# A change to a kernel

A Trainium2 kernel in raw Bass. Each change is traced through the code before it is run; then its result is given, and at the end why.

## The inputs

From the reference program:

~~~python
kernel_name = 'mk_xattn_ffn_d1_seqx_r2_6a9774'
~~~

The reference program's inputs, by name, type and shape:

~~~text
x: float32 [8, 512, 2048]
ctx_4096: float32 [8, 512, 2048]
L0_ffn_gate: float32 [8, 16]
L0_ffn_kernel: float32 [2048, 2048]
L0_ffn_bias: float32 [2048]
L0_ffn_lora_A: float32 [16, 32, 2048]
L0_ffn_lora_B: float32 [16, 2048, 32]
L0_ffn_lora_A_shared: float32 [32, 2048]
L0_ffn_lora_B_shared: float32 [2048, 32]
~~~

## The kernel

This version passes the check below. Parts that the changes do not touch are left out, as marked.

~~~python
from contextlib import ExitStack
import concourse.bass as bass
import numpy as np
from concourse import mybir
FP32 = mybir.dt.float32
FP16 = mybir.dt.float16
F32R = mybir.dt.float32r
U32 = mybir.dt.uint32
ALU = mybir.AluOpType
ACT = mybir.ActivationFunctionType
AXX = mybir.AxisListType.X
P = 128
B, L, D = 8, 512, 2048
TT = L // P
GC = 512
GPB = D // GC
NG = B * GPB
CT = GC // P
HALF = L // 2
TOPK = int(2 * np.log(L))
NT = B * TT
KT = D // P
# ... lines 23 to 27 left out
TSCALE = 2.0 ** 10
QSCALE = 2.0 ** 9
HSCALE = 1024.0
AXSCALE = 2.0 ** -21
ER, EI, OR, OI = range(4)
TURN = (2, 3, 0, 1)
# ... lines 34 to 37 left out
    even = 2 * np.pi * n * f / HALF
    odd = 2 * np.pi * n * (2 * f + 1) / L
# ... lines 40 to 51 left out
        return np.ascontiguousarray(a.reshape(2, P, 4, P).transpose(1, 0, 2, 3), dtype=dt)
# ... lines 53 to 55 left out
def ahead(b, g, k):
    c = (g + k) // GPB
    return (b + c if c else b), (g + k) % GPB
def piece(b, g, h):
    return 2 * GPB * b + 2 * g + h - GPB * B
def later(b, i):
    return not (isinstance(b, int) and b == 0 and i == 0)
def build(nc, x, ctx, gateT, w, bias, lora_a, lora_bT, lora_as, lora_bsT, fwd_tab, inv_tab, eye, rank_sel, nyq_mask, fwd_pair, out):
# ... lines 64 to 73 left out
    with ExitStack() as outer:
# ... lines 75 to 89 left out
        ps = outer.enter_context(nc.psum_tensor("ps", [P, 8, 512], FP32))
# ... lines 91 to 94 left out
        nyq = sb("nyq", [P, 1], FP32, mid)
# ... lines 96 to 113 left out
        with ExitStack() as st:
# ... lines 115 to 152 left out
            with nc.Block() as block:
# ... lines 154 to 203 left out
                def _(pe):
# ... lines 205 to 216 left out
                    for i in range(8):
                        if i >= 4:
                            pe.wait_ge(s_bt_out, i - 3)
                        for k in range(NLT):
                            last = nc.tensor.matmul(ps[:, 4 + i % 4, :],
# ... lines 222 to 226 left out
                def _(dve):
# ... lines 228 to 239 left out
                    for t in range(2 * TT):
                        dve.wait_ge(s_xs[t % TT], 16 * (t // TT + 1))
                        for c in range(TT):
                            last = nc.vector.bn_stats(bn[:, t, 6 * c:6 * c + 6], xs[:, t % TT, c * 512:(c + 1) * 512])
                        last.then_inc(s_xs_used, 1)
                    dve.wait_ge(s_xs_used, 2 * TT)
                    for t in range(2 * TT):
                        last = nc.vector.bn_aggr(mv[:, t, :], bn[:, t, :])
# ... lines 248 to 273 left out
        with ExitStack() as st:
# ... lines 275 to 282 left out
            spe = sb("spe", [P, 2, 2, 3, GC], FP32, st)
            spo = sb("spo", [P, 2, 2, 2, GC], FP32, st)
            mr = sb("mr", [P, 4, GC], FP32, st)
            mi = sb("mi", [P, 4, GC], FP32, st)
            mhr = sb("mhr", [P, 2, GC], FP32, st)
            mhi = sb("mhi", [P, 2, GC], FP32, st)
            cp = sb("cp", [P, 4, GC], FP32, st)
            op = sb("op", [P, 2, 4, GC], FP32, st)
            eo = sb("eo", [P, CT, L], FP32, st)
            cr = sb("cr", [P, CT, L], FP32, st)
            wd = sb("wd", [P, CT, L], FP32, st)
# ... lines 294 to 300 left out
            wsum = sb("wsum", [P, KT], FP32, st)
            wtop = sb("wtop", [P, 4], FP32, st)
# ... lines 303 to 315 left out
            s_wst = sem("s_wst", st)
# ... lines 317 to 334 left out
            cprod = sem("cprod", st)
            cp_sum = sem("cp_sum", st)
            cp_turn = sem("cp_turn", st)
            corr_spec = sem("corr_spec", st)
            corr_out = sem("corr_out", st)
# ... lines 340 to 345 left out
            exp_ok = sem("exp_ok", st)
# ... lines 347 to 351 left out
            w_spec = sem("w_spec", st)
            oprod = sem("oprod", st)
            pair_sum = sem("pair_sum", st)
            op_sum = sem("op_sum", st)
            hi_sum = sem("hi_sum", st)
# ... lines 357 to 362 left out
            wx_used = sem("wx_used", st)
            top_ok = sem("top_ok", st)
            topall_ok = sem("topall_ok", st)
            scale_ok = sem("scale_ok", st)
            wch_ok = sem("wch_ok", st)
            wcl_ok = sem("wcl_ok", st)
            with nc.Block() as block:
                @block.sync
                def _(sp):
# ... lines 372 to 383 left out
                    def load_weights(b, g, h):
                        sp.dma_start(wc[:, :], w_b[b - B // 2, g, :, h * (D // 2):(h + 1) * (D // 2)]).then_inc(s_wc, 16)
                    def store_weights(b, g, h):
                        m = piece(b, g, h)
                        sp.wait_ge(wch_ok, m + 1)
                        sp.wait_ge(wcl_ok, m + 1)
                        half_cols = slice(h * (D // 2), (h + 1) * (D // 2))
                        sp.dma_start(w_pair_b[0, b - B // 2, g, :, half_cols], wch[:, :]).then_inc(s_wst, 16)
                        sp.dma_start(w_pair_b[1, b - B // 2, g, :, half_cols], wcl).then_inc(s_wst, 16)
                    def step(b, g, more, lead, far, last, rows, convert):
                        n = GPB * b + g
                        if far:
                            load_row(*ahead(b, g, 3))
                            load_query(*ahead(b, g, 3))
                        if not convert:
                            sp.wait_ge(row_used, n + 1)
                            sp.dma_start(xrow[:, :], w_t[n]).then_inc(s_wx, 16)
                        elif rows:
                            sp.wait_ge(row_used, n + 1)
                            nb, nt = ahead(b, g, 1)
                            sp.dma_start(xrow[:, :], x_g[nb + 2, :, nt, :]).then_inc(s_xrow, 16)
                        if convert:
                            store_weights(b, g, 0)
                            sp.wait_ge(s_wst, 32 * piece(b, g, 0) + 32)
                            load_weights(b, g, 1)
                        if not last:
                            load_context(*ahead(b, g, 4))
                        if not convert:
# ... lines 412 to 427 stand in the diff
                    sp.wait_ge(a_spec, 4)
                    load_ctx(sp, 0, 2)
# ... lines 430 to 435 left out
                    with sp.Fori(1, B // 2) as b:
                        for g in range(GPB):
                            step(b, g, True, True, True, False, True, False)
                    load_weights(B // 2, 0, 0)
# ... lines 440 to 450 left out
                def _(pool):
# ... lines 452 to 458 left out
                    def rest_of_u(b, g):
                        m, k = GPB * b + g, g % 2
                        for i, h in enumerate((1, 0)):
                            pool.wait_ge(u_hi, 2 * m + i + 1)
                            nc.gpsimd.tensor_tensor(cgl[:, k, 2 * h:2 * h + 2, :], cg[:, k, 2 * h:2 * h + 2, :], uh[:, 2 * h:2 * h + 2, :],
                                                    ALU.subtract).then_inc(u_lo, 1)
                    def fold_q(b, g):
                        m, k = GPB * b + g, g % 2
                        if later(b, g):
                            pool.wait_ge(q_lo, 2 * m)
                        pool.wait_ge(q_norm, 4 * m + 4)
                        nc.gpsimd.tensor_tensor(qa[:, :, :], xg[:, k, 0:2, :], xg[:, k, 2:4, :], ALU.add).then_inc(q_fold, 1)
                        nc.gpsimd.tensor_tensor(xg[:, k, 0:2, :], xg[:, k, 0:2, :], xg[:, k, 2:4, :], ALU.subtract).then_inc(q_fold, 1)
                    def rest_of_q(b, g):
                        m, k = GPB * b + g, g % 2
                        pool.wait_ge(q_fold, 2 * m + 2)
                        for h, src in enumerate((qa[:, :, :], xg[:, k, 0:2, :])):
                            pool.wait_ge(q_hi, 2 * m + h + 1)
                            nc.gpsimd.tensor_tensor(ql[k][:, 2 * h:2 * h + 2, :], src, qh[:, 2 * h:2 * h + 2, :], ALU.subtract).then_inc(q_lo, 1)
                    def corr_sums(b, g):
                        m = GPB * b + g
# ... lines 480 to 501 stand in the diff
                                nc.gpsimd.tensor_tensor(op[:, 1, i, :], mhi[:, 0, :], mhi[:, 1, :], ALU.subtract).then_inc(op_sum, 1)
                    def next_rows(b):
# ... lines 504 to 507 left out
                        nc.gpsimd.tensor_tensor(nbn[:, :], nm1[:, :], rsn[:, :], ALU.mult).then_inc(rsn_ok, 1)
                    def step(b, g, more, lead, far, rows):
                        if more:
                            fold_q(*ahead(b, g, 2))
                        if lead:
                            corr_sums(*ahead(b, g, 1))
                        out_sums(b, g)
                        if far:
                            subtract_row(*ahead(b, g, 3))
                        if rows and g == GPB - 1:
                            next_rows(b)
                        if more:
                            rest_of_q(*ahead(b, g, 2))
                        if far:
                            rest_of_u(*ahead(b, g, 3))
# ... lines 523 to 549 left out
                def _(act):
                    def normalise(b, g):
# ... lines 552 to 559 left out
                        for t in range(TT):
                            nc.scalar.activation(xg[:, k, t, :], xg[:, k, t, :], ACT.Identity,
                                                 bias=nbb[:, t:t + 1], scale=rsb[:, t:t + 1]).then_inc(q_norm, 1)
                    def high_of_q(b, g):
                        m, k = GPB * b + g, g % 2
                        if later(b, g):
                            act.wait_ge(q_spec, 4 * m)
                        for h, src in enumerate((qa[:, :, :], xg[:, k, 0:2, :])):
                            act.wait_ge(q_fold, 2 * m + h + 1)
                            nc.scalar.activation(qh[:, 2 * h:2 * h + 2, :], src, ACT.Copy).then_inc(q_hi, 1)
                    def high_of_u(b, g):
                        m, k = GPB * b + g, g % 2
                        if later(b, g):
                            act.wait_ge(a_spec, 4 * m)
                        for i, h in enumerate((1, 0)):
                            act.wait_ge(u_sub, 2 * m + i + 1)
                            nc.scalar.activation(uh[:, 2 * h:2 * h + 2, :], cg[:, k, 2 * h:2 * h + 2, :], ACT.Copy).then_inc(u_hi, 1)
                    def turn_row(b, g):
                        m = GPB * b + g
                        act.wait_ge(cp_sum, 2 * m + 2)
                        nc.scalar.activation(cp[0:1, EI, :], cp[0:1, EI, :], ACT.Copy, scale=-1.0).then_inc(cp_turn, 1)
# ... lines 581 to 602 stand in the diff
                        nc.scalar.activation(nmax[:, :], m16[:, :, 0], ACT.Copy, scale=-1.0 / (QSCALE * TSCALE)).then_inc(nmax_ok, 1)
                        act.wait_ge(nmax_ok, m + 1)
                        for j in range(CT):
                            nc.scalar.activation(ps[:, j, :], cr[:, j, :], ACT.Exp, bias=nmax[:, j:j + 1],
                                                 scale=1.0 / (QSCALE * TSCALE)).then_inc(exp_ok, 1)
                    def sums_of_top(b, g):
                        m = GPB * b + g
                        act.wait_ge(top12_ok, m + 1)
                        for j in range(CT):
                            nc.scalar.activation(m12[:, j, :], m16[:, j, 0:TOPK], ACT.Exp, bias=nmax[:, j:j + 1],
                                                 scale=1.0 / (QSCALE * TSCALE), accum_out=zsum[:, j:j + 1]).then_inc(z_ok, 1)
                    def divide_w(b, g):
                        m = GPB * b + g
                        act.wait_ge(rz_ok, m + 1)
                        for j in range(CT):
                            act.wait_ge(exp_ok, 4 * m + j + 1)
                            nc.scalar.activation(ps[:, j, :], ps[:, j, :], ACT.Copy, scale=rz[:, j:j + 1]).then_inc(w_scaled, 1)
                    def transposed_out(b, g):
                        n = GPB * b + g
                        if later(b, g):
                            act.wait_ge(w_spec, 8 * n)
                        for k in range(4):
                            act.wait_ge(wt_spec, 4 * n + k + 1)
                            nc.scalar.activation(wt[:, 0, k, :], ps[:, k, :], ACT.Copy, scale=WSCALE).then_inc(wt_hi, 1)
                    def weights_high(b, g, h):
# ... lines 628 to 633 stand in the diff
                        n = GPB * b + g
                        act.wait_ge(s_wx, 16 * n + 16)
                        nc.scalar.activation(xrow[:, :], xrow[:, :], ACT.Abs, accum_out=wsum[:, bass.ds(n, 1)]).then_inc(wx_used, 1)
                    def row_statistics(b, g):
                        n = GPB * b + g
                        if g == 0 and later(b, g):
                            act.wait_ge(rsn_ok, 2 * b)
                        act.wait_ge(s_xrow, 16 * n + 16)
                        nc.scalar.activation(xrow[:, :], xrow[:, :], ACT.Copy, accum_out=rsum[:, g:g + 1]).then_inc(row_sum, 1)
                        act.wait_ge(row_sum, n + 1)
                        nc.scalar.activation(nm1[:, g:g + 1], rsum[:, g:g + 1], ACT.Copy, scale=-1.0 / D).then_inc(row_mean, 1)
                        act.wait_ge(row_mean, n + 1)
                        nc.scalar.activation(xrow[:, :], xrow[:, :], ACT.Square, bias=nm1[:, g:g + 1], accum_out=ssq[:, g:g + 1]).then_inc(row_used, 1)
                        if g == GPB - 1:
# ... lines 648 to 654 stand in the diff
                        if more:
                            high_of_q(*ahead(b, g, 2))
                        if rows:
                            row_statistics(b, g)
                        if lead:
                            turn_row(*ahead(b, g, 1))
                        if far:
# ... lines 662 to 680 stand in the diff
                    nc.scalar.activation(fth[:, :, :, :], ft[:, :, :, :], ACT.Copy).then_inc(tab_hi, 1)
                    nc.scalar.activation(fnh[:, :, :, :], ft[:, :, OR:OI + 1, :], ACT.Copy, scale=-1.0).then_inc(tab_hi, 1)
                    act.wait_ge(tab_lo, 1)
                    nc.scalar.activation(fnl[:, :, :, :], ftl[:, :, OR:OI + 1, :], ACT.Copy, scale=-1.0).then_inc(tab_hi, 1)
# ... lines 685 to 698 left out
                    exponentials(0, 0)
                    sums_of_top(0, 0)
                    divide_w(0, 0)
                    for g in range(GPB):
                        step(0, g, True, True, True, True, False)
# ... lines 704 to 710 stand in the diff
                        step(B - 3, g, True, True, True, True, True)
                    for g in range(GPB):
                        step(B - 2, g, True, True, True, False, True)
# ... lines 714 to 716 left out
                def _(pe):
                    def forward_u(kind, k, part, fresh):
                        for r in range(2):
                            row = 2 * part + r
                            if fresh or kind < OR:
                                high, rest = fth[:, r, kind, :], ftl[:, r, kind, :]
# ... lines 723 to 729 stand in the diff
                        for k in range(2):
                            for i, (tab, val) in enumerate(((0, 0), (1, 0), (0, 1))):
                                last = nc.tensor.matmul(ps[:, bank, :], fp[:, tab, k, kind, :], pair[val][:, 2 * part + k, :],
                                                        start=(k == 0 and i == 0), stop=(k == 1 and i == 2))
                        return last
                    def c_spectrum(b, g):
                        m, k = GPB * b + g, g % 2
                        pe.wait_ge(u_lo, 2 * m + 1)
                        for i in range(4):
                            if later(b, g):
                                pe.wait_ge(corr_out, 4 * m - 3 + i)
# ... lines 741 to 756 left out
                    def transpose_w(b, g):
                        n = GPB * b + g
                        pe.wait_ge(w_ready, 4 * n + 4)
                        for k in range(4):
                            for j in range(CT):
                                last = nc.tensor.transpose(ps[:, k, j * P:(j + 1) * P], wd[:, j, k * P:(k + 1) * P], ident[:, :])
                            last.then_inc(wt_spec, 1)
                    def weight_spectra(b, g, lead):
                        n = GPB * b + g
                        pe.wait_ge(wt_lo, 4 * n + 4)
                        for i in range(4):
                            forward_pair(i, (ER, EI)[i % 2], (wt[:, 0], wt[:, 1]), i // 2).then_inc(w_spec, 1)
                        if lead:
                            pe.wait_ge(cprod, 4 * n + 8)
                        for i in range(4):
                            forward_pair(4 + i, (OR, OI)[i % 2], (wt[:, 0], wt[:, 1]), i // 2).then_inc(w_spec, 1)
# ... lines 773 to 787 stand in the diff
                        n = GPB * b + g
                        pe.wait_ge(hi_sum, 2 * n + 2)
                        for t in TURN:
                            pe.wait_ge(op_sum, 6 * n + (4 if t > 1 else 6))
                            for s in range(4):
                                last = nc.tensor.matmul(ps[:, 4 + TURN[t], :], it[:, s, (t % 2) * P:(t % 2 + 1) * P], op[:, t // 2, s, :],
                                                        start=(s == 0), stop=(s == 3))
                            last.then_inc(out_spec, 1)
                    def step(b, g, more, lead):
                        transpose_w(b, g)
                        if lead:
                            q_spectrum(*ahead(b, g, 1))
                        weight_spectra(b, g, lead)
                        if lead:
                            correlation(*ahead(b, g, 1))
                        if more:
                            c_spectrum(*ahead(b, g, 2))
                            v_spectrum(*ahead(b, g, 2))
                        output(b, g)
# ... lines 807 to 817 left out
                    with pe.Fori(1, B - 1) as b:
                        for g in range(GPB):
                            step(b, g, True, True)
                    for g in range(GPB):
                        step(B - 1, g, g + 2 < GPB, g + 1 < GPB)
                @block.vector
# ... lines 824 to 846 stand in the diff
                        nc.vector.tensor_scalar(wtop[:, 2:3].bitcast(U32), wtop[:, 1:2].bitcast(U32), 0x7F800000, None, ALU.bitwise_and).then_inc(own, 1)
                        dve.wait_ge(own, 2)
                        nc.vector.reciprocal(wtop[:, 3:4], wtop[:, 2:3]).then_inc(own, 1)
                        nc.vector.tensor_scalar(w_back[:, :], wtop[:, 2:3], 1.0 / (16384.0 * HSCALE), None, ALU.mult)
                        dve.wait_ge(own, 3)
                        nc.vector.tensor_scalar(w_scale[:, :], wtop[:, 3:4], 16384.0, None, ALU.mult).then_inc(scale_ok, 1)
                    def w_rest(b, g):
                        n = GPB * b + g
                        if later(b, g):
                            dve.wait_ge(w_spec, 8 * n)
                        for k in range(4):
# ... lines 858 to 900 stand in the diff
                        for j in range(CT):
                            nc.vector.max(m16[:, j, 0:8], cr[:, j, :]).then_inc(own, 1)
                        for j in range(CT):
                            dve.wait_ge(own, 6 if j == 0 else j + 3)
                            nc.vector.match_replace(eo[:, j, :], m16[:, j, 0:8], cr[:, j, :], NEG).then_inc(max_ok if j == 0 else own, 1)
                        for i, j in enumerate((1, 2, 3, 0)):
                            dve.wait_ge(own, min(7 + i, 9))
                            nc.vector.max(m16[:, j, 8:16], eo[:, j, :]).then_inc(own, 1)
                        dve.wait_ge(own, 13)
                        nc.vector.memset(m16[:, :, TOPK:16], NEG).then_inc(own, 1)
# ... lines 911 to 919 stand in the diff
                            dve.wait_ge(w_scaled, 4 * m + j + 1)
                            nc.vector.scalar_tensor_tensor(out=wd[:, j, :], in0=eo[:, j, :], scalar=NEG, in1=ps[:, j, :],
                                                           op0=ALU.is_le, op1=ALU.mult).then_inc(w_ready, 1)
                    def add_output(b, g):
                        n = GPB * b + g
                        dve.wait_ge(s_xr, 16 * n + 16)
                        for i, t in enumerate(TURN):
# ... lines 927 to 955 stand in the diff
                        step(B - 1, g, g + 1 < GPB, True)
        mid.close()
        with ExitStack() as st:
            w_hi = sb("w_hi", [P, KT, D], FP16, st)
            w_lo = sb("w_lo", [P, KT, D], FP16, st)
            a_f = sb("a_f", [P, 2, KT, RANK], FP32, st)
            a_hi = sb("a_hi", [P, KT, 2, RANK], FP16, st)
            a_lo = sb("a_lo", [P, KT, 2, RANK], FP16, st)
            xt = sb("xt", [P, 2, D], FP32, st)
            h = sb("h", [P, D], FP32, st)
            h_hi = sb("h_hi", [P, 2, KT, P], FP16, st)
            h_lo = sb("h_lo", [P, 2, KT, P], FP16, st)
# ... lines 968 to 1008 left out
            with nc.Block() as block:
# ... lines 1010 to 1035 left out
                    def step(b, t, more):
                        n = TT * b + t
                        sp.wait_ge(y_ok, 4 * n + 4)
                        sp.dma_start(out_t[b, :, t, :], xt[:, t % 2, :]).then_inc(s_out[t % 2], 16)
                        if more:
                            if t == 0 and not (isinstance(b, int) and b == B - 1):
                                sp.wait_ge(ab_lo, 2 * b + 2)
                                load_ab(b + 1)
                            sp.wait_ge(s_out[t % 2], 16 * (2 * b + t // 2 + 1))
                            load(*ahead(b, t, 2))
                            if t == TT - 2 and not (isinstance(b, int) and b == B - 1):
                                sp.wait_ge(vl_ok, TT * b + TT)
                                load_last(b + 1)
# ... lines 1049 to 1076 left out
                def _(act):
# ... lines 1078 to 1098 left out
                    def high_of_ab(b):
# ... lines 1100 to 1102 left out
                        nc.scalar.activation(a_hi[:, :, :, :].rearrange("p k s r -> p s k r"), a_f[:, :, :, :], ACT.Copy,
                                             scale=a_scale[:, 0:1]).then_inc(ab_hi, 1)
# ... lines 1105 to 1107 left out
                    def step(b, t, more):
                        high_of_ax(b, t)
                        if more:
                            normalise(*ahead(b, t, 1))
                            if t == TT - 1:
                                high_of_ab(b + 1)
                            high_of_h(*ahead(b, t, 1))
# ... lines 1115 to 1126 left out
                def _(pe):
                    def transposes(b, t):
# ... lines 1129 to 1132 left out
                        for q in range(4):
                            for c in range(4):
                                i = 4 * q + c
                                last = nc.tensor.transpose(ps[:, 4 + q, c * P:(c + 1) * P], h[:, i * P:(i + 1) * P], ident[:, :])
                            last.then_inc(ht_spec, 1)
                    def adapter_in(b, t):
# ... lines 1139 to 1144 left out
                        for i in range(KT):
# ... lines 1146 to 1148 left out
                            last = nc.tensor.matmul(dst, h_lo[:, k, i, :], high, start=False, stop=(i == KT - 1))
                        last.then_inc(ax_spec, 1)
                    def chunk(b, t, c):
# ... lines 1152 to 1155 left out
                        for i in range(KT):
# ... lines 1157 to 1160 left out
                            last = nc.tensor.matmul(ps[:, c, :], h_lo[:, k, i, :], w_hi[:, i, cols], start=False, stop=(i == KT - 1))
# ... lines 1162 to 1174 left out
                    def step(b, t, more):
                        nxt = ahead(b, t, 1)
                        chunk(b, t, 0)
                        adapter_out(b, t)
                        chunk(b, t, 1)
                        if more:
                            transposes(*nxt)
                        chunk(b, t, 2)
                        chunk(b, t, 3)
                        if more:
                            adapter_in(*nxt)
# ... lines 1186 to 1195 left out
                def _(dve):
                    def statistics(b, t):
# ... lines 1198 to 1200 left out
                        for c in range(4):
                            last = nc.vector.bn_stats(bn2[:, c, :], xt[:, k, c * 512:(c + 1) * 512])
# ... lines 1203 to 1230 left out
                    def rest_of_ab(b):
                        dve.wait_ge(ab_hi, 2 * b + 1)
                        for s in range(2):
                            last = nc.vector.scalar_tensor_tensor(out=a_lo[:, :, s, :], in0=a_f[:, s, :, :], scalar=a_scale[:, 0:1],
# ... lines 1235 to 1256 left out
                    def step(b, t, more):
                        n, nxt = TT * b + t, ahead(b, t, 1)
                        rest_of_ax(b, t)
                        if more:
                            statistics(*nxt)
                        finish(b, t, 0)
                        dve.wait_ge(y_ok, 4 * n + 1)
                        add_adapter(b, t)
                        if more and t == TT - 1:
                            rest_of_ab(b + 1)
                        finish(b, t, 1)
                        if more:
                            rest_of_h(*nxt)
                        finish(b, t, 2)
                        finish(b, t, 3)
                        if more:
                            adapter(*nxt)
# ... lines 1274 to 1314 left out
~~~

## The check

Each version is built for the chip and then run in the instruction-level simulator with its race detector on. The run must end, and the outputs must be finite and agree with the reference within bounds. A version can fail by a data race, a semaphore race, a deadlock, NaN or inf, wrong values, a read of memory that it has not written, or a refusal by the build. The simulator fills memory that was never written with NaN and refuses most reads of bytes that still belong to an earlier tile.

## Change 1, to the kernel above

~~~diff
--- before.py
+++ after.py
@@ -412,16 +412,16 @@
                             sp.wait_ge(wx_used, n + 1)
                             nb, nt = ahead(b, g, 1)
                             sp.dma_start(xrow[:, :], x_g[nb + 2, :, nt, :]).then_inc(s_xrow, 16)
+                        if convert:
+                            store_weights(b, g, 1)
+                            if lead:
+                                sp.wait_ge(s_wst, 32 * piece(b, g, 1) + 32)
+                                load_weights(*ahead(b, g, 1), 0)
                         sp.wait_ge(out_add, 4 * n + 4)
                         sp.dma_start(x2_g[b, :, :, g * GC:(g + 1) * GC], xv[:, :, :]).then_inc(s_st, 16)
                         if lead:
                             sp.wait_ge(s_st, 16 * n + 16)
                             load_residual(*ahead(b, g, 1))
-                        if convert:
-                            store_weights(b, g, 1)
-                            if lead:
-                                sp.wait_ge(s_wst, 32 * piece(b, g, 1) + 32)
-                                load_weights(*ahead(b, g, 1), 0)
                     load_residual(0, 0)
                     sp.dma_start(xrow[:, :], x_g[2, :, 0, :]).then_inc(s_xrow, 16)
                     load_row(0, 1)
@@ -480,22 +480,26 @@
                         if later(b, g):
                             pool.wait_ge(corr_spec, 4 * m)
                         pool.wait_ge(cprod, 4 * m + 4)
-                        nc.gpsimd.tensor_tensor(cp[:, 0::2, :], mr[:, 0::2, :], mr[:, 1::2, :], ALU.add).then_inc(cp_sum, 1)
-                        nc.gpsimd.tensor_tensor(cp[:, 1::2, :], mi[:, 1::2, :], mi[:, 0::2, :], ALU.subtract).then_inc(cp_sum, 1)
+                        nc.gpsimd.tensor_tensor(cp[:, 0::2, :], eo[:, 0::2, :], eo[:, 1::2, :], ALU.add).then_inc(cp_sum, 1)
+                        nc.gpsimd.tensor_tensor(cp[:, 1::2, :], cr[:, 1::2, :], cr[:, 0::2, :], ALU.subtract).then_inc(cp_sum, 1)
                     def out_sums(b, g):
                         n = GPB * b + g
                         if later(b, g):
                             pool.wait_ge(out_spec, 4 * n)
-                        for h in range(2):
+                        for h, (re, im) in enumerate(((mr, mi), (wd, mr))):
                             r, i = 2 * h, 2 * h + 1
-                            pool.wait_ge(oprod, 8 * n + 4 * h + 1)
-                            nc.gpsimd.tensor_tensor(mr[:, 0:2, :], mr[:, 0:2, :], mr[:, 2:4, :], ALU.add).then_inc(pair_sum, 1)
-                            pool.wait_ge(oprod, 8 * n + 4 * h + 2)
-                            nc.gpsimd.tensor_tensor(mi[:, 0:2, :], mi[:, 0:2, :], mi[:, 2:4, :], ALU.add).then_inc(pair_sum, 1)
+                            pool.wait_ge(oprod, 8 * n + (1, 5)[h])
+                            nc.gpsimd.tensor_tensor(re[:, 0:2, :], re[:, 0:2, :], re[:, 2:4, :], ALU.add).then_inc(pair_sum, 1)
+                            if h == 0:
+                                pool.wait_ge(oprod, 8 * n + 2)
+                                nc.gpsimd.tensor_tensor(im[:, 0:2, :], im[:, 0:2, :], im[:, 2:4, :], ALU.add).then_inc(pair_sum, 1)
                             pool.wait_ge(pair_sum, 4 * n + 2 * h + 1)
-                            nc.gpsimd.tensor_tensor(op[:, 0, r, :], mr[:, 0, :], mr[:, 1, :], ALU.add).then_inc(op_sum, 1)
+                            nc.gpsimd.tensor_tensor(op[:, 0, r, :], re[:, 0, :], re[:, 1, :], ALU.add).then_inc(op_sum, 1)
+                            if h == 1:
+                                pool.wait_ge(oprod, 8 * n + 6)
+                                nc.gpsimd.tensor_tensor(im[:, 0:2, :], im[:, 0:2, :], im[:, 2:4, :], ALU.add).then_inc(pair_sum, 1)
                             pool.wait_ge(pair_sum, 4 * n + 2 * h + 2)
-                            nc.gpsimd.tensor_tensor(op[:, 0, i, :], mi[:, 0, :], mi[:, 1, :], ALU.subtract).then_inc(op_sum, 1)
+                            nc.gpsimd.tensor_tensor(op[:, 0, i, :], im[:, 0, :], im[:, 1, :], ALU.subtract).then_inc(op_sum, 1)
                             if h == 0:
                                 pool.wait_ge(oprod, 8 * n + 4)
                                 nc.gpsimd.tensor_tensor(op[:, 1, r, :], mhr[:, 0, :], mhr[:, 1, :], ALU.add).then_inc(op_sum, 1)
@@ -581,22 +585,27 @@
                     def store_spectrum(b, g, which):
                         m, k = GPB * b + g, g % 2
                         spec, kept = ((a_spec, v_out), (c_spec, c_out))[which]
+                        even, odd = TURN[0], TURN[2]
+                        if later(b, g) and later(b, g - 1):
+                            act.wait_ge(oprod, 8 * m - 12)
                         act.wait_ge(spec, 4 * m + 1)
-                        nc.scalar.activation(spe[:, k, which, 0::2, :], ps[:, ER, :].unsqueeze(1).broadcast_to([P, 2, GC]),
+                        nc.scalar.activation(spe[:, k, which, 0::2, :], ps[:, even, :].unsqueeze(1).broadcast_to([P, 2, GC]),
                                              ACT.Copy).then_inc(kept, 1)
                         act.wait_ge(spec, 4 * m + 2)
-                        nc.scalar.activation(spe[:, k, which, 1, :], ps[:, EI, :], ACT.Copy, scale=nyq[:, 0:1]).then_inc(kept, 1)
+                        nc.scalar.activation(spe[:, k, which, 1, :], ps[:, even + 1, :], ACT.Copy, scale=nyq[:, 0:1]).then_inc(kept, 1)
                         act.wait_ge(kept, 4 * m + 1)
-                        nc.scalar.activation(spe[0:1, k, which, 2, :], ps[0:1, EI, :], ACT.Copy).then_inc(kept, 1)
+                        nc.scalar.activation(spe[0:1, k, which, 2, :], ps[0:1, even + 1, :], ACT.Copy).then_inc(kept, 1)
+                        if later(b, g) and later(b, g - 1):
+                            act.wait_ge(oprod, 8 * m - 8)
                         act.wait_ge(spec, 4 * m + 4)
-                        nc.scalar.activation(spo[:, k, which, :, :], ps[:, OR:OI + 1, :], ACT.Copy, scale=(-1.0, 1.0)[which]).then_inc(kept, 1)
+                        nc.scalar.activation(spo[:, k, which, :, :], ps[:, odd:odd + 2, :], ACT.Copy, scale=(-1.0, 1.0)[which]).then_inc(kept, 1)
                     def corr_to_sbuf(b, g):
                         m = GPB * b + g
                         if later(b, g):
                             act.wait_ge(w_ready, 4 * m)
                         for j in range(CT):
                             act.wait_ge(corr_spec, 4 * m + j + 1)
-                            nc.scalar.activation(eo[:, j, :], ps[:, j, :], ACT.Copy).then_inc(corr_out, 1)
+                            nc.scalar.activation(eo[:, j, :], ps[:, TURN[j], :], ACT.Copy).then_inc(corr_out, 1)
                     def exponentials(b, g):
                         m = GPB * b + g
                         act.wait_ge(max_ok, m + 1)
@@ -628,6 +637,8 @@
                         m = piece(b, g, h)
                         if not (isinstance(m, int) and m == 0):
                             act.wait_ge(s_wst, 32 * m)
+                        else:
+                            act.wait_ge(scale_ok, 1)
                         act.wait_ge(s_wc, 16 * m + 16)
                         nc.scalar.activation(wch[:, :], wc[:, :], ACT.Copy, scale=w_scale[:, 0:1]).then_inc(wch_ok, 1)
                     def sum_of_weights(b, g):
@@ -648,7 +659,6 @@
                             act.wait_ge(row_used, n + 1)
                             nc.scalar.activation(ve1[:, :], ssq[:, :], ACT.Identity, bias=eps1[:, 0:1], scale=QSCALE ** -2 / D).then_inc(ve_ok, 1)
                     def step(b, g, more, lead, far, rows, convert):
-                        n = GPB * b + g
                         transposed_out(b, g)
                         if convert:
                             weights_high(b, g, 0)
@@ -662,19 +672,19 @@
                             normalise(*ahead(b, g, 3))
                         if lead:
                             corr_to_sbuf(*ahead(b, g, 1))
+                        if convert:
+                            weights_high(b, g, 1)
                         if more:
-                            act.wait_ge(oprod, 8 * n + 8)
                             store_spectrum(*ahead(b, g, 2), 1)
                             store_spectrum(*ahead(b, g, 2), 0)
+                        if lead:
+                            exponentials(*ahead(b, g, 1))
                         if far:
                             high_of_u(*ahead(b, g, 3))
                         if lead:
-                            exponentials(*ahead(b, g, 1))
                             sums_of_top(*ahead(b, g, 1))
                             divide_w(*ahead(b, g, 1))
-                        if convert:
-                            weights_high(b, g, 1)
-                        else:
+                        if not convert:
                             sum_of_weights(b, g)
                     act.wait_ge(eps_ok, 1)
                     act.wait_ge(s_tabs, 64)
@@ -704,7 +714,6 @@
                     with act.Fori(1, B // 2) as b:
                         for g in range(GPB):
                             step(b, g, True, True, True, True, False)
-                    act.wait_ge(scale_ok, 1)
                     for g in range(GPB):
                         step(B // 2, g, True, True, True, True, True)
                     for g in range(GPB):
@@ -723,7 +732,7 @@
                             else:
                                 high, rest = fnh[:, r, kind - OR, :], fnl[:, r, kind - OR, :]
                             for i, (tab, val) in enumerate(((high, uh[:, row, :]), (rest, uh[:, row, :]), (high, cgl[:, k, row, :]))):
-                                last = nc.tensor.matmul(ps[:, kind, :], tab, val, start=(fresh and r == 0 and i == 0),
+                                last = nc.tensor.matmul(ps[:, TURN[kind], :], tab, val, start=(fresh and r == 0 and i == 0),
                                                         stop=(r == 1 and i == 2), skip_group_check=not fresh)
                         return last
                     def forward_pair(bank, kind, pair, part):
@@ -773,15 +782,15 @@
                     def correlation(b, g):
                         m = GPB * b + g
                         pe.wait_ge(cp_turn, m + 1)
-                        if later(b, g):
-                            pe.wait_ge(oprod, 8 * m - 4)
-                        else:
+                        if not later(b, g):
                             pe.wait_ge(v_out, 4)
                         for j in range(CT):
+                            if later(b, g):
+                                pe.wait_ge(oprod, 8 * m - (6 if j < 2 else 4))
                             for h in range(2):
                                 for i in range(2):
                                     s = 2 * h + i
-                                    last = nc.tensor.matmul(ps[:, j, h * HALF:(h + 1) * HALF], cp[:, s, j * P:(j + 1) * P],
+                                    last = nc.tensor.matmul(ps[:, TURN[j], h * HALF:(h + 1) * HALF], cp[:, s, j * P:(j + 1) * P],
                                                             it[:, s, :], start=(i == 0), stop=(i == 1))
                             last.then_inc(corr_spec, 1)
                     def output(b, g):
@@ -824,23 +833,24 @@
                 def _(dve):
                     def corr_products(b, g):
                         m, k = GPB * b + g, g % 2
-                        if later(b, g) and later(b, g - 1):
-                            dve.wait_ge(op_sum, 6 * m - 6)
                         dve.wait_ge(v_out, 4 * m + 4)
                         dve.wait_ge(q_spec, 4 * m + 2)
-                        nc.vector.tensor_tensor(mr[:, 0:2, :], ps[:, 4:6, :], spe[:, k, 0, 0:2, :], ALU.mult).then_inc(cprod, 1)
-                        nc.vector.tensor_tensor(mi[:, 0:2, :], ps[:, 4:6, :], spe[:, k, 0, 1:3, :], ALU.mult).then_inc(cprod, 1)
+                        nc.vector.tensor_tensor(eo[:, 0:2, :], ps[:, 4:6, :], spe[:, k, 0, 0:2, :], ALU.mult).then_inc(cprod, 1)
+                        if later(b, g):
+                            dve.wait_ge(exp_ok, 4 * m)
+                        nc.vector.tensor_tensor(cr[:, 0:2, :], ps[:, 4:6, :], spe[:, k, 0, 1:3, :], ALU.mult).then_inc(cprod, 1)
                         dve.wait_ge(q_spec, 4 * m + 4)
-                        nc.vector.tensor_tensor(mr[:, 2:4, :], ps[:, 6:8, :], spo[:, k, 0, :, :], ALU.mult).then_inc(cprod, 1)
-                        nc.vector.tensor_tensor(mi[:, 2:4, :], ps[:, 6:8, :], spo[:, k, 0, ::-1, :], ALU.mult).then_inc(cprod, 1)
+                        nc.vector.tensor_tensor(eo[:, 2:4, :], ps[:, 6:8, :], spo[:, k, 0, :, :], ALU.mult).then_inc(cprod, 1)
+                        nc.vector.tensor_tensor(cr[:, 2:4, :], ps[:, 6:8, :], spo[:, k, 0, ::-1, :], ALU.mult).then_inc(cprod, 1)
                     def weights_rest(b, g, h):
                         dve.wait_ge(wch_ok, piece(b, g, h) + 1)
                         nc.vector.scalar_tensor_tensor(out=wcl, in0=wc[:, :], scalar=w_scale[:, 0:1], in1=wch[:, :],
                                                        op0=ALU.mult, op1=ALU.subtract).then_inc(wcl_ok, 1)
+                    def largest_weight():
+                        dve.wait_ge(wx_used, KT)
+                        nc.vector.tensor_reduce(wtop[:, 0:1], wsum[:, :], AXX, ALU.max).then_inc(top_ok, 1)
                     def weight_scales():
                         dve.sem_clear(own)
-                        dve.wait_ge(wx_used, KT)
-                        nc.vector.tensor_reduce(wtop[:, 0:1], wsum[:, :], AXX, ALU.max).then_inc(top_ok, 1)
                         dve.wait_ge(topall_ok, 1)
                         nc.vector.tensor_scalar(wtop[:, 1:2], wtop[:, 1:2], 1e-30, None, ALU.max).then_inc(own, 1)
                         dve.wait_ge(own, 1)
@@ -858,43 +868,42 @@
                             dve.wait_ge(wt_hi, 4 * n + k + 1)
                             nc.vector.scalar_tensor_tensor(out=wt[:, 1, k, :], in0=ps[:, k, :], scalar=WSCALE, in1=wt[:, 0, k, :],
                                                            op0=ALU.mult, op1=ALU.subtract).then_inc(wt_lo, 1)
-                    def out_products(b, g, lead):
+                    def products_even(b, g):
                         n, k = GPB * b + g, g % 2
+                        split = "p (a r) c -> p a r c"
+                        both = ps[:, 0:4, :].rearrange(split, a=2)
                         dve.wait_ge(c_out, 4 * n + 4)
+                        if later(b, g):
+                            dve.wait_ge(op_sum, 6 * n)
+                        dve.wait_ge(w_spec, 8 * n + 4)
+                        nc.vector.tensor_tensor(mr[:, :, :].rearrange(split, a=2), both, spe[:, k, :, 0:2, :], ALU.mult).then_inc(oprod, 1)
+                        nc.vector.tensor_tensor(mi[:, :, :].rearrange(split, a=2), both, spe[:, k, :, 1:3, :], ALU.mult).then_inc(oprod, 1)
+                        nc.vector.tensor_tensor(mhr[:, :, :], ps[:, 0:2, :], spe[:, k, 1, 0:2, :], ALU.mult).then_inc(oprod, 1)
+                        nc.vector.tensor_tensor(mhi[:, :, :], ps[:, 0:2, :], spe[:, k, 1, 1:3, :], ALU.mult).then_inc(oprod, 1)
+                    def products_odd(b, g, lead):
+                        n, k = GPB * b + g, g % 2
                         split = "p (a r) c -> p a r c"
-                        for h in range(2):
-                            if h == 0:
-                                dve.wait_ge(cp_sum, 2 * n + (4 if lead else 2))
-                            else:
-                                dve.wait_ge(op_sum, 6 * n + 1)
-                            dve.wait_ge(w_spec, 8 * n + 4 * h + 4)
-                            bank = 4 * h
-                            wl, wlh = ps[:, bank:bank + 2, :], ps[:, bank:bank + 4, :].rearrange(split, a=2)
-                            if h == 0:
-                                v_r, v_i, z_r, z_i = spe[:, k, :, 0:2, :], spe[:, k, :, 1:3, :], spe[:, k, 1, 0:2, :], spe[:, k, 1, 1:3, :]
-                            else:
-                                v_r, v_i, z_r, z_i = spo[:, k, :, :, :], spo[:, k, :, ::-1, :], spo[:, k, 1, :, :], spo[:, k, 1, ::-1, :]
-                            nc.vector.tensor_tensor(mr[:, :, :].rearrange(split, a=2), wlh, v_r, ALU.mult).then_inc(oprod, 1)
-                            if h == 1:
-                                dve.wait_ge(op_sum, 6 * n + 2)
-                            nc.vector.tensor_tensor(mi[:, :, :].rearrange(split, a=2), wlh, v_i, ALU.mult).then_inc(oprod, 1)
-                            if h == 0:
-                                nc.vector.tensor_tensor(mhr[:, :, :], wl, z_r, ALU.mult).then_inc(oprod, 1)
-                                nc.vector.tensor_tensor(mhi[:, :, :], wl, z_i, ALU.mult).then_inc(oprod, 1)
-                        dve.wait_ge(op_sum, 6 * n + 4)
-                        nc.vector.tensor_tensor(mhr[:, 1, :], ps[:, 5, :], spo[:, k, 1, 1, :], ALU.mult)
-                        nc.vector.tensor_tensor(mhi[:, 1, :], ps[:, 5, :], spo[:, k, 1, 0, :], ALU.mult)
+                        both = ps[:, 4:8, :].rearrange(split, a=2)
+                        dve.wait_ge(w_spec, 8 * n + 8)
+                        nc.vector.tensor_tensor(wd[:, :, :].rearrange(split, a=2), both, spo[:, k, :, :, :], ALU.mult).then_inc(oprod, 1)
+                        dve.wait_ge(cp_sum, 2 * n + (4 if lead else 2))
+                        nc.vector.tensor_tensor(cr[:, 0, :], ps[:, 5, :], spo[:, k, 1, 1, :], ALU.mult)
+                        nc.vector.tensor_tensor(cr[:, 1, :], ps[:, 5, :], spo[:, k, 1, 0, :], ALU.mult)
+                        dve.wait_ge(op_sum, 6 * n + 1)
+                        nc.vector.tensor_tensor(mr[:, :, :].rearrange(split, a=2), both, spo[:, k, :, ::-1, :], ALU.mult).then_inc(oprod, 1)
                         dve.wait_ge(oprod, 8 * n + 6)
                         nc.vector.tensor_tensor(ps[:, 6, :], ps[:, 4, :], spo[:, k, 1, 0, :], ALU.mult).then_inc(oprod, 1)
                         nc.vector.tensor_tensor(ps[:, 7, :], ps[:, 4, :], spo[:, k, 1, 1, :], ALU.mult).then_inc(oprod, 1)
                         dve.wait_ge(oprod, 8 * n + 7)
-                        nc.vector.tensor_tensor(op[:, 1, OR, :], ps[:, 6, :], mhr[:, 1, :], ALU.add).then_inc(hi_sum, 1)
+                        nc.vector.tensor_tensor(op[:, 1, OR, :], ps[:, 6, :], cr[:, 0, :], ALU.add).then_inc(hi_sum, 1)
                         dve.wait_ge(oprod, 8 * n + 8)
-                        nc.vector.tensor_tensor(op[:, 1, OI, :], ps[:, 7, :], mhi[:, 1, :], ALU.subtract).then_inc(hi_sum, 1)
-                    def top_lags(b, g):
+                        nc.vector.tensor_tensor(op[:, 1, OI, :], ps[:, 7, :], cr[:, 1, :], ALU.subtract).then_inc(hi_sum, 1)
+                    def top_lags(b, g, convert):
                         m = GPB * b + g
                         dve.sem_clear(own)
                         dve.wait_ge(corr_out, 4 * m + 4)
+                        if later(b, g):
+                            dve.wait_ge(hi_sum, 2 * m)
                         nc.vector.tensor_tensor(cr[:, :, 0:HALF], eo[:, :, 0:HALF], eo[:, :, HALF:L], ALU.add).then_inc(own, 1)
                         nc.vector.tensor_tensor(cr[:, :, HALF:L], eo[:, :, 0:HALF], eo[:, :, HALF:L], ALU.subtract).then_inc(own, 1)
                         dve.wait_ge(own, 2)
@@ -911,9 +920,12 @@
                         dve.wait_ge(own, 14)
                         for j in range(CT):
                             nc.vector.match_replace(eo[:, j, :], m16[:, j, 8:16], eo[:, j, :], NEG).then_inc(top12_ok if j == 0 else own, 1)
+                        if convert:
+                            weights_rest(*convert, 1)
                         dve.wait_ge(z_ok, 4 * m + 4)
                         if later(b, g):
                             dve.wait_ge(wt_spec, 4 * m)
+                            dve.wait_ge(op_sum, 6 * m - 1)
                         nc.vector.reciprocal(rz[:, :], zsum[:, :]).then_inc(rz_ok, 1)
                         for j in range(CT):
                             dve.wait_ge(own, max(15, 14 + j))
@@ -927,29 +939,34 @@
                             dve.wait_ge(out_spec, 4 * n + i + 1)
                             nc.vector.scalar_tensor_tensor(out=xv[:, t, :], in0=ps[:, 4 + i, :], scalar=1.0 / (WSCALE * TSCALE),
                                                            in1=xv[:, t, :], op0=ALU.mult, op1=ALU.add).then_inc(out_add, 1)
-                    def step(b, g, lead, convert):
+                    def step(b, g, lead, convert, first=False):
                         w_rest(b, g)
                         if lead:
                             corr_products(*ahead(b, g, 1))
+                        if first:
+                            weight_scales()
                         if convert:
                             weights_rest(b, g, 0)
-                        out_products(b, g, lead)
+                        products_even(b, g)
+                        products_odd(b, g, lead)
                         if lead:
-                            top_lags(*ahead(b, g, 1))
+                            top_lags(*ahead(b, g, 1), (b, g) if convert else None)
+                        elif convert:
+                            weights_rest(b, g, 1)
                         add_output(b, g)
-                        if convert:
-                            weights_rest(b, g, 1)
                     dve.wait_ge(tab_hi, 1)
                     nc.vector.tensor_tensor(ftl[:, :, :, :], ft[:, :, :, :], fth[:, :, :, :], ALU.subtract).then_inc(tab_lo, 1)
                     corr_products(0, 0)
-                    top_lags(0, 0)
+                    top_lags(0, 0, None)
                     for g in range(GPB):
                         step(0, g, True, False)
                     with dve.Fori(1, B // 2) as b:
                         for g in range(GPB):
                             step(b, g, True, False)
-                    weight_scales()
-                    with dve.Fori(B // 2, B - 1) as b:
+                    largest_weight()
+                    for g in range(GPB):
+                        step(B // 2, g, True, True, g == 0)
+                    with dve.Fori(B // 2 + 1, B - 1) as b:
                         for g in range(GPB):
                             step(b, g, True, True)
                     for g in range(GPB):
~~~

### Trace

1. The hunks in order.
 - SP `step`: `store_weights(b, g, 1)` and the next `load_weights` move ahead of the `out_add` wait.
 - Pool: `corr_sums` reads `eo`/`cr` instead of `mr`/`mi`. `out_sums` uses (mr, mi) for h=0 and (wd, mr) for h=1, in a new order.
 - ACT `store_spectrum`: reads banks TURN, with `oprod` waits 8m-12 and 8m-8. `corr_to_sbuf` reads bank TURN[j].
 - ACT `weights_high`: takes the `scale_ok` wait for piece 0.
 - ACT `step`: `n` and the old `oprod` wait go; `weights_high(…,1)` and `exponentials` move up; the top-level `scale_ok` wait goes.
 - PE: `forward_u` and `correlation` write bank TURN; the correlation waits are split.
 - DVE: `corr_products` writes `eo`/`cr`. `largest_weight` is split off. `out_products` becomes `products_even` and `products_odd`, using `wd`, `cr` and `mr`. `top_lags` gains waits and `weights_rest(…,1)`. `weight_scales` moves into the first convert step.

2. Bank mapping. TURN = (2,3,0,1), so kinds ER, EI, OR, OI go to banks 2, 3, 0, 1. `store_spectrum` reads `even`=2, 3, and `odd:odd+2` = 0:2, which match. Correlation j goes to TURN[j] and is copied to `eo[:, j]`, also matching. `c_spectrum` waits `corr_out, 4*m-3+i`, which is copy i of m-1, out of the very bank it then writes. The lines of `v_spectrum` are left out, but its visible helper `forward_u` maps both spectra alike. `forward_pair` keeps banks 0..7 by number.

3. Does `correlation` overwrite banks still being read? For m = n+1, j<2 waits `8*m-6` = 8n+2: the `mr` and `mi` products, the only readers of banks 2 and 3, are done. j≥2 waits 8n+4: the `mhr`/`mhi` products on banks 0 and 1 are done too. For m=0, `v_out, 4` stands in. All `oprod` increments come from DVE in order: four in `products_even`, then wd=5, mr=6, ps6=7, ps7=8. Bank hazard closed.

4. `spe`/`spo` slots. m reuses the slot of m-2. 8m-12 = 8(m-2)+4 covers every `spe` read, and 8m-8 = 8(m-2)+8 covers every `spo` read, including the two uncounted `cr` products, which precede counts 6..8 on DVE's FIFO queue. At m=0 and m=1 `later` skips the wait; at m=2 the waits are 4 and 8.

5. `eo` as product storage. DVE `corr_products(m)` writes it after `top_lags(m-1)` read it: `w_rest(m-1)`, just before it, waits for `wt_hi`, which follows `w_ready` 4m through PE's `wt_spec`. Pool reads it after `cprod 4m+4`. ACT refills it in `corr_to_sbuf(m)` after `corr_spec 4m+j+1`, which follows `cp_turn m+1`, which follows `cp_sum 2m+2`. Pool is therefore finished. Closed.

6. `cr`. ACT's `exponentials(m-1)` reads it, and the new `exp_ok, 4*m` guards the overwrite. Then `products_odd(n)` writes `cr[:, 0:2]`: can Pool's `corr_sums(n+1)` still read? The line before is `cp_sum, 2*n + 4`. Without lead it is 2n+2, and the last `exponentials` is ordered through `w_scaled`, which `top_lags(n)` waited for. `top_lags(m)` waits `hi_sum, 2*m` before refilling `cr`. The read-after-write in `hi_sum` follows waits on counts 7 and 8, later in the FIFO than the `cr` writes.

7. `mr` and `wd` in the odd half. `mr` is rewritten after `op_sum 6n+1`, Pool's first sum, which reads `mr[:, 0]` and `mr[:, 1]`. Per n, `op_sum` counts 4 for h=0 and 2 for h=1, so 6. `wd` is rewritten after `w_spec 8n+8`, and PE's `transpose_w(n)` precedes that through `wt_spec` and `wt_lo`. The next writer, `top_lags(n+1)`, waits `6*m - 1` = 6n+5: Pool's h=1 real sum, the last reader of `wd`, since the imaginary part lies in `mr`. `products_even` waits `op_sum 6n` before reusing `mr`, `mi`, `mhr` and `mhi`. For n=1 that is 6, all of step 0.

8. Pool counts: h=0 waits `oprod` 8n+1, +2 and +4; h=1 waits 8n+5 for `wd` and 8n+6 for `mr`. `pair_sum` is 4n+1..4n+4 in program order, matching `4*n+2*h+1` and `+2`. The arithmetic is the old one with new names: `op[0,2]` = wd0+wd1, `op[0,3]` = mr0-mr1, and the high parts take `cr` where they took `mhr[:,1]` and `mhi[:,1]`. Pool touches no PSUM, and each DVE instruction with two PSUM inputs would read zeros in the second by the Trainium skill's PSUM page. The `op[:, 1, OR]` add takes `ps` and `cr`, so one. The product `ps[:, 6]` takes `ps[:, 4]` and `spo`, also one.

9. `op` and output banks. DVE writes `op[:, 1, OR]` after `op_sum 6n+1`, itself behind Pool's `out_spec 4n`. PE `output(n)` waits `hi_sum 2n+2`, after DVE's last read of banks 4..7, then `op_sum` 4 or 6. Unchanged meaning.

10. ACT order: can moving `exponentials(n+1)` ahead of `high_of_u(n+3)` cycle? `max_ok` needs `top_lags(n+1)`, which needs `products_odd(n)` and Pool's `corr_sums(n+1)` and `out_sums(n)`. In Pool's step these precede `subtract_row` and `rest_of_u(n+3)`. PE in this step needs `u_lo` of n+2 only, made a step earlier. DVE then waits `z_ok`, reached after `high_of_u`, whose `u_sub` comes from Pool after `out_sums(n)` and whose `a_spec` from PE's `v_spectrum(n+2)`, fed by the earlier `store_spectrum`. No cycle. `exponentials` writes banks 0..3 after ACT's own reads of them and after `a_spec` shows PE done.

11. Second weight piece. ACT `weights_high(…,1)` waits `s_wc`, loaded by SP after `wcl_ok` for piece 0, which DVE gives before `products_even`. SP issues that load before `load_context(n+4)`. DVE's `weights_rest(…,1)` inside `top_lags` waits `wch_ok`, given before `exponentials` on ACT. SP's earlier store then waits only for those; `out_add(n)` comes later from DVE. At the last step `elif convert` supplies the piece, so SP is not stranded. Loads of `wc` still wait for `s_wst`. The definition of `wcl` is left out; it already had to survive from before the products until its store.

12. Scales. `largest_weight` waits `wx_used, KT` = 16, the steps of b=0..3. At (4,0) ACT does `transposed_out` then waits `scale_ok`; DVE does `w_rest`, `corr_products`, `weight_scales`. `corr_products` needs `q_spec`, `v_out` and `exp_ok`, none behind ACT's wait. The sender of `topall_ok` is left out; the old DVE waited for it even earlier, before `w_rest`. `piece(4,0,0)` is the int 0, so the `else` fires once. The clear of `own`: `top_lags` totals 2+4+3+4+1+3 = 17 and waits for 17 at j=3; `weight_scales` waits for its 3. Both clears are ordered.

13. The removed `n` in ACT `step` has no remaining reader in the printed body. No buffer is added, so space is unchanged.

14. No fault was found. The riskiest new access is the `cr` scratch in `products_odd`, closed by `cp_sum, 2*n + (4 if lead else 2)` and by `exp_ok, 4*m`. What remains is the unprinted `wcl`, `load_*` and Pool `topall_ok` lines. The forecast is a pass.

Verdict before the run: it passes the check (chance of passing: 85 in 100).

### Result

The version passed the check. It also gave the right result on a Trainium2 chip.

## Why change 1 passed

A near version deadlocked:

~~~text
DeadlockException: Deadlock detected!
simulate(): machine quiescent with 46 timeline(s) still parked — deadlock:
  core 0 I-1649: parked on SemWait { wait: SyncWait { sync_type: semaphore, id: 153, ant_name: Some("cprod"), wait_mode: sem_ge_reg, wait_value: None, wait_reg: Some("Pool_tmp_1646") }, receive_overhead_ns: 35 }
  core 0 I-3239: parked on SemWait { wait: SyncWait { sync_type: semaphore, id: 184, ant_name: Some("scale_ok"), wait_mode: sem_ge_imm, wait_value: Some(1), wait_reg: None }, receive_overhead_ns: 4 }
[cut]
~~~

From that version to this one:

~~~diff
--- before.py
+++ after.py
@@ -638,4 +638,6 @@
                         if not (isinstance(m, int) and m == 0):
                             act.wait_ge(s_wst, 32 * m)
+                        else:
+                            act.wait_ge(scale_ok, 1)
                         act.wait_ge(s_wc, 16 * m + 16)
                         nc.scalar.activation(wch[:, :], wc[:, :], ACT.Copy, scale=w_scale[:, 0:1]).then_inc(wch_ok, 1)
@@ -713,5 +715,4 @@
                         for g in range(GPB):
                             step(b, g, True, True, True, True, False)
-                    act.wait_ge(scale_ok, 1)
                     for g in range(GPB):
                         step(B // 2, g, True, True, True, True, True)
~~~

It could most easily have broken at the first converting step, `step(B // 2, 0, ...)`, where the change moves `weight_scales()` behind `w_rest` and `corr_products` on DVE.

DVE then raises `scale_ok` only after `w_rest` has passed `dve.wait_ge(wt_hi, 4 * n + k + 1)`. ACT raises `wt_hi` in `transposed_out`, the first call of its `step`.

The near version kept `act.wait_ge(scale_ok, 1)` before that step. ACT waited for `scale_ok`, so no `transposed_out`, no `wt_hi`, and DVE never reached `weight_scales()`. The message parks I-3239 on `scale_ok` >= 1. Pool parked on `cprod` fits too: `corr_products` stands behind `w_rest`. The parked DVE wait is not in the visible part of the message, so `wt_hi` as the other half is likely, read from the code.

The passing version puts the wait in the `else` of `weights_high`, taken only for `m == 0`. `transposed_out` comes first, so DVE gets `wt_hi`. `corr_products(4, 1)` needs `exp_ok` 68, raised in ACT's previous step. The wait still stands before the first use of `w_scale`.

The rule, from the code: an in-order engine may not wait before the work its signaller needs first.

The trace in hindsight. The forecast was right. Step 12 decided it: "ACT does `transposed_out` then waits `scale_ok`; DVE does `w_rest`, `corr_products`, `weight_scales`", which is the order the near version lacked. Its sums recount: `own` is 2+4+3+4+1+3 = 17, and `piece(4,0,0)` is 32 - 32 = 0.

Step 14 names `cr` as the riskiest access; the near version shows a fault at the `scale_ok` wait, which step 12 had closed. Left-out lines carried part of step 2 (`v_spectrum`), step 11 (`wcl` and some loads) and step 12 (the sender of `topall_ok`). The simulator pass settles those doubts for the check, and the chip run gave the right result too.

To carry over. When a computation moves behind other waits on its engine, list what those waits need from the engine that waits for its result, and check that the consumer's wait stands after that work and before the first use.
